# A change to a kernel

A Trainium2 kernel in Tile for eight cores. Each change is traced through the code before it is run; then its result is given, and at the end why.

## The inputs

From the reference program:

~~~python
kernel_name = 'mk_adaln_ffn_d1_seqx_r8_f92179'
_drawn_inputs = setup_float32
def setup_float32(seed: int=0):
    np.random.seed(seed)
    _w = jnp.asarray
    def _rec_inputs():
        import jax
        import jax.numpy as jnp
        _rk = jax.random.key(0)
        x = 7.22e-05 + 1 * jax.random.normal(jax.random.fold_in(_rk, 1), (16, 128, 256), jnp.float32)
        _lenS = 128 - jax.random.randint(jax.random.fold_in(_rk, 7), (16,), 0, max(1, 128 // 4) + 1, jnp.int32)
        _lenS2 = 128 - jax.random.randint(jax.random.fold_in(_rk, 8), (16,), 0, max(1, 128 // 4) + 1, jnp.int32)
        cond_2048 = jax.random.bernoulli(jax.random.fold_in(_rk, 11), 0.5063, (16, 256)).astype(jnp.float32)
        return (x, cond_2048)
    x, cond_2048 = _rec_inputs()
    def _L0_cond_setup():
        import jax, jax.numpy as jnp
        import numpy as np
        NH = 8
        NEG = -1e+30
        key = jax.random.key(0)
        k1, k2, k3, k4 = jax.random.split(key, 4)
        B, D, T = (4, 128, 256)
        x = jax.random.normal(k1, (B, D, T), dtype=jnp.float32)
        mask = jax.random.randint(k2, (B, T), 0, 2).astype(jnp.float32)
        lim = float(np.sqrt(6.0 / (D + D)))
        Wq = jax.random.uniform(k3, (D, D), dtype=jnp.float32, minval=-lim, maxval=lim)
        Wo = jax.random.uniform(k4, (D, D), dtype=jnp.float32, minval=-lim, maxval=lim)
        return {'x': x, 'mask': mask, 'Wq': Wq, 'Wo': Wo}
    _L0_cond_all = _L0_cond_setup()
    _L0_cond_in = {k: v for k, v in _L0_cond_all.items() if k in ('Wq', 'Wo')}
    del _L0_cond_all
    def _L0_ffn_setup():
        import jax, jax.numpy as jnp
        import numpy as np
        B, S, H, I, E = (2, 256, 256, 176, 8)
        TOP_K = 2
        key = jax.random.key(0)
        k0, k1, k2, k3, k4 = jax.random.split(key, 5)
        scale = float(np.sqrt(2.0 / (H + I)))
        return {'hidden_states': jax.random.normal(k0, (B, S, H), dtype=jnp.float32), 'router_w': jax.random.normal(k1, (E, H), dtype=jnp.float32) * H ** (-0.5), 'gate_w': jax.random.normal(k2, (E, I, H), dtype=jnp.float32) * scale, 'up_w': jax.random.normal(k3, (E, I, H), dtype=jnp.float32) * scale, 'down_w': jax.random.normal(k4, (E, H, I), dtype=jnp.float32) * scale}
    _L0_ffn_all = _L0_ffn_setup()
    _L0_ffn_in = {k: v for k, v in _L0_ffn_all.items() if k in ('router_w', 'gate_w', 'up_w', 'down_w')}
    del _L0_ffn_all
    return {'x': x, 'cond_2048': cond_2048, 'L0_cond_Wq': _L0_cond_in['Wq'], 'L0_cond_Wo': _L0_cond_in['Wo'], 'L0_ffn_router_w': _L0_ffn_in['router_w'], 'L0_ffn_gate_w': _L0_ffn_in['gate_w'], 'L0_ffn_up_w': _L0_ffn_in['up_w'], 'L0_ffn_down_w': _L0_ffn_in['down_w']}
def setup_float32(seed=0):
    import zlib
    import numpy as np
    out = dict(_drawn_inputs(seed))
    spreads = {}
    factors = {}
    for name, (base, spread) in spreads.items():
        noise = np.random.default_rng([zlib.crc32(name.encode()), seed]).standard_normal(out[name].shape)
        drawn = base * np.exp(spread * noise) if base else spread * noise
        out[name] = jnp.asarray(drawn.astype(out[name].dtype))
    for name, factor in factors.items():
        out[name] = (out[name] * factor).astype(out[name].dtype)
    return out
def setup_inputs():
    return {k: jnp.asarray(v).astype(jnp.bfloat16) for k, v in setup_float32(0).items()}
~~~

## The kernel

This version passes the check below.

~~~python
import numpy as np
import concourse.bass as bass
from concourse import mybir
from concourse.masks import make_identity
from concourse.replica_groups import get_cc_xor_peer_info
F32, BF16, U32 = mybir.dt.float32, mybir.dt.bfloat16, mybir.dt.uint32
ACTF = mybir.ActivationFunctionType
ALU = mybir.AluOpType
ET = mybir.EngineType
NEG = 1.0e30
E, I, H, NH, DK = 8, 176, 256, 8, 16
NJ = E * I // 128
def input_shard_spec():
    c = ("core_a", "core_b", "hbm")
    return {"x": (c, None, None), "cond_2048": (c, None)}
def consts():
    sel = np.zeros((E, E * I), np.float32)
    for e in range(E):
        sel[e, e * I:(e + 1) * I] = NEG
    return sel
def kernel(tc, ins, outs):
    nc = tc.nc
    import ml_dtypes
    x, mask = ins["x"], ins["cond_2048"]
    out = outs[0]
    cdram = nc.inline_tensor(consts().astype(ml_dtypes.bfloat16), name="kconst")
    with tc.tile_pool(name="sb", bufs=1) as sb, \
         tc.tile_pool(name="wk", bufs=3) as wk, \
         tc.tile_pool(name="pt", bufs=4) as ptp, \
         tc.tile_pool(name="psS", bufs=2, space=bass.MemoryType.PSUM) as psS, \
         tc.tile_pool(name="psC", bufs=1, space=bass.MemoryType.PSUM) as psC, \
         tc.tile_pool(name="psY", bufs=1, space=bass.MemoryType.PSUM) as psY, \
         tc.tile_pool(name="psW", bufs=2, space=bass.MemoryType.PSUM) as psW, \
         nc.allow_low_precision("bf16 operands"), \
         tc.manual_schedule(engines={ET.PE, ET.Activation, ET.DVE, ET.SP, ET.Pool}):
        xs = sb.tile([128, 2, 256], BF16, name="xs")
        mbc = sb.tile([128, 2, 256], BF16, name="mbc")
        wq = sb.tile([128, 128], BF16, name="wq")
        wo = sb.tile([128, 128], BF16, name="wo")
        rw = sb.tile([E, 256], BF16, name="rw")
        sel = sb.tile([128, E * I], BF16, name="sel")
        gT = sb.tile([128, 2, E * I], BF16, name="gT")
        uT = sb.tile([128, 2, E * I], BF16, name="uT")
        wdr = sb.tile([128, E, 2, I], BF16, name="wdr")
        wd = sb.tile([128, 2, E, I], BF16, name="wd")
        dT = sb.tile([128, NJ, 256], BF16, name="dT")
        ident = sb.tile([128, 128], BF16, name="ident")
        nc.sync.dma_start(out=wq[:], in_=ins["L0_cond_Wq"][:, :])
        nc.scalar.dma_start(out=xs[:, 0, :], in_=x[0, :, :])
        nc.sync.dma_start(out=mbc[:], in_=mask[:, :].partition_broadcast(128))
        nc.sync.dma_start(out=xs[:, 1, :], in_=x[1, :, :])
        nc.sync.dma_start(out=wo[:], in_=ins["L0_cond_Wo"][:, :])
        make_identity(nc, ident[:])
        nc.gpsimd.dma_start(out=rw[:], in_=ins["L0_ffn_router_w"][:, :])
        nc.gpsimd.dma_start(out=wdr[:], in_=ins["L0_ffn_down_w"][:, :, :].rearrange("e (p a) i -> p e a i", a=2))
        nc.gpsimd.memset(sel[:], 0.0)
        nc.gpsimd.dma_start(out=sel[0:E, :], in_=cdram[:, :])
        nc.sync.dma_start_transpose(out=gT[:], in_=ins["L0_ffn_gate_w"][:, :, :].rearrange("e i h -> (e i) h"))
        nc.sync.dma_start_transpose(out=uT[:], in_=ins["L0_ffn_up_w"][:, :, :].rearrange("e i h -> (e i) h"))
        zz = sb.tile([128, 128], BF16, name="zz")
        wqp = sb.tile([128, NH, 32], BF16, name="wqp")
        c128 = sb.tile([128, NH], BF16, name="c128")
        onesb = sb.tile([128, NH], BF16, name="onesb")
        nc.vector.memset(zz[:], 0.0)
        nc.vector.memset(wqp[:], 0.0)
        nc.vector.memset(c128[:], 1.0 / 128)
        nc.vector.memset(onesb[:], 1.0)
        iota = sb.tile([128, E], F32, name="iota")
        nc.gpsimd.iota(iota[:], [[1, E]], base=0, channel_multiplier=0, allow_small_or_imprecise_dtypes=True)
        oh = [sb.tile([128, 128], BF16, name=f"oh{b}") for b in range(2)]
        for b in range(2):
            nc.gpsimd.memset(oh[b][:], 0.0)
        for a in range(2):
            nc.gpsimd.tensor_copy(wd[:, a], wdr[:, :, a, :])
        for a in range(2):
            nc.sync.dma_start_transpose(out=dT[:, :, a * 128:(a + 1) * 128], in_=wd[:, a, :, :].rearrange("p e i -> p (e i)"))
        def bank(pool, name, dt=F32, banks=1):
            n = banks * (512 if dt == F32 else 1024)
            return pool.tile([128, n], dt, name=name)
        def wtile(dt=F32):
            return bank(psW, "w", dt)
        warm = bank(psY, "py")
        def warmup(n):
            for _ in range(n):
                nc.tensor.matmul(warm[:, 0:128], lhsT=zz[:], rhs=zz[:], start=True, stop=True, skip_group_check=True)
        T = lambda name, shp, dt=BF16: [sb.tile(shp, dt, name=f"{name}{b}") for b in range(2)]
        xm, nm, nxm, XT, rm = (T(n, s) for n, s in (("xm", [128, 256]), ("nm", [128, 256]), ("nxm", [128, 256]), ("XT", [128, 2, 128]), ("rm", [128, 128])))
        VM, ndl, cx, cT, y = (T(n, s) for n, s in (("VM", [128, 2, NH, 17]), ("ndl", [128, NH]), ("cx", [128, 2, NH, 16]), ("cT", [128, 256]), ("y", [128, 256])))
        wfac = T("wfac", [128, 1], F32)
        qT = [T(f"qT{b}", [128, 256]) for b in range(2)]
        woT = sb.tile([128, 128], BF16, name="woT")
        rT = sb.tile([128, 2, E], BF16, name="rT")
        hgw = lambda g: wqp[:, g * 4:(g + 1) * 4, :].rearrange("p h d -> p (h d)")
        pqs, pvs, pcs, Ps = {}, {}, {}, {}
        def qmm(b, g):
            pqs[b, g] = bank(psC, "pc") if (b, g) == (0, 1) else wtile()
            nc.tensor.matmul(pqs[b, g][:, 0:256], lhsT=hgw(g), rhs=xs[:, b, :], start=True, stop=True)
        def qcp(b, g):
            nc.vector.tensor_tensor(out=qT[b][g][:], in0=pqs[b, g][:, 0:256], in1=mbc[:, b, :], op=ALU.mult)
        def xmul(b):
            nc.vector.tensor_tensor(out=xm[b][:], in0=xs[:, b, :], in1=mbc[:, b, :], op=ALU.mult)
        def vmm(b):
            pv = wtile()[:, 0:272].rearrange("p (k h c) -> p k h c", k=2, c=17)
            for k in range(2):
                ks = slice(k * 128, (k + 1) * 128)
                nc.tensor.matmul(pv[:, k, :, 0:16], lhsT=xm[b][:, ks], rhs=wqp[:, :, 0:16], start=True, stop=True, skip_group_check=True)
                nc.tensor.matmul(pv[:, k, :, 16], lhsT=mbc[:, b, ks], rhs=c128[:], start=True, stop=True, skip_group_check=True)
            pvs[b] = pv
        def vcp(b):
            nc.vector.tensor_copy(VM[b][:], pvs[b])
        def uniform(b):
            junk = wk.tile([128, 256], BF16, name="junk")
            nx = wk.tile([128, 1], F32, name="nx")
            nd = wk.tile([128, 1], F32, name="nd")
            nc.vector.scalar_tensor_tensor(out=junk[:], in0=mbc[:, b, :], scalar=1.0, in1=xs[:, b, :], op0=ALU.subtract, op1=ALU.mult, accum_out=nx[:])
            nc.vector.tensor_scalar(out=nm[b][:], in0=mbc[:, b, :], scalar1=1.0, scalar2=None, op0=ALU.subtract, op1=ALU.add, accum_out=nd[:])
            nc.vector.tensor_scalar(out=nxm[b][:], in0=nm[b][:], scalar1=nx[:, 0:1], scalar2=None, op0=ALU.mult)
            nc.vector.tensor_scalar(out=ndl[b][:], in0=onesb[:], scalar1=nd[:, 0:1], scalar2=1.0 / 128, op0=ALU.mult, op1=ALU.mult)
        def smm(b, h2):
            g, hl = h2 // 2, (h2 % 2) * 2
            pS = bank(psS, "pS", banks=2)
            for k in range(2):
                for d in range(2):
                    r = 32 * (hl + d)
                    nc.tensor.matmul(pS[:, d * 512 + k * 256:d * 512 + (k + 1) * 256], lhsT=qT[b][g][r:r + 32, k * 128:(k + 1) * 128],
                                     rhs=qT[b][g][r:r + 32, :], start=True, stop=True)
            Ps[b, h2] = pS
        def ex(b, h2):
            P = ptp.tile([128, 2, 2, 256], BF16, name="P")
            nc.scalar.activation(P[:].rearrange("p d k q -> p (d k q)"), Ps[b, h2][:], ACTF.Exp, scale=0.25)
            Ps[b, h2] = P
        def ctx(b, h2):
            if h2 == 0:
                pcs[b] = bank(psC, "pc")[:].rearrange("p (a f) -> p a f", a=2)[:, :, 0:136].rearrange("p a (h c) -> p a h c", c=17)
            for d in range(2):
                h = h2 * 2 + d
                for qt in range(2):
                    for k in range(2):
                        nc.tensor.matmul(pcs[b][:, qt, h, :], lhsT=Ps[b, h2][:, d, k, qt * 128:(qt + 1) * 128], rhs=VM[b][:, k, h, :],
                                         start=(h == 0 and qt == 0 and k == 0), stop=False, skip_group_check=True)
        def init(b):
            for qt in range(2):
                qs = slice(qt * 128, (qt + 1) * 128)
                nc.tensor.matmul(pcs[b][:, qt, :, 0:16], lhsT=nxm[b][:, qs], rhs=wqp[:, :, 0:16], start=False, stop=False, skip_group_check=True)
                nc.tensor.matmul(pcs[b][:, qt, :, 16], lhsT=nm[b][:, qs], rhs=ndl[b][:], start=False, stop=False, skip_group_check=True)
        def norm(b, g):
            rc = wk.tile([128, 2, 4, 1], F32, name="rc")
            hs = slice(g * 4, (g + 1) * 4)
            nc.vector.reciprocal(rc[:], pcs[b][:, :, hs, 16:17])
            nc.vector.tensor_tensor(out=cx[b][:, :, hs, :], in0=pcs[b][:, :, hs, 0:16], in1=rc[:].to_broadcast([128, 2, 4, 16]), op=ALU.mult)
        def cpy(b, out, in_):
            if b:
                nc.scalar.copy(out, in_)
            else:
                nc.vector.tensor_copy(out, in_)
        pX, pr, v8s = {}, {}, {}
        M = T("M", [128, E])
        def rproj(b):
            if b:
                pX[b] = bank(psS, "pS", banks=2)
                pm = pX[b][:, 0:8]
                pr[b] = pX[b][:, 512:520]
            else:
                pm = bank(psY, "py")[:, 0:8]
            for qt in range(2):
                nc.tensor.matmul(pm, lhsT=cx[b][:, qt].rearrange("p h c -> p (h c)"), rhs=rT[:, qt, :], start=(qt == 0), stop=(qt == 1))
            nc.vector.tensor_copy(M[b][:], pm)
        def ctrans(b):
            pT = bank(psC, "pc", BF16) if b else wtile(BF16)
            for qt in range(2):
                nc.tensor.transpose(pT[:, qt * 128:(qt + 1) * 128], cx[b][:, qt].rearrange("p h c -> p (h c)"), ident[:])
            cpy(b, cT[b][:], pT[:, 0:256])
        def rlog(b):
            if not b:
                pr[b] = wtile()[:, 0:8]
            nc.tensor.matmul(pr[b], lhsT=woT[:], rhs=M[b][:], start=True, stop=True)
            v8 = v8s[b] = wk.tile([128, 8], F32, name="v8")
            nc.vector.max(out=v8[:], in_=pr[b])
        def rarg(b):
            i8 = wk.tile([128, 8], U32, name="i8")
            nc.vector.max_index(out=i8[:], in_max=v8s[b][:], in_values=pr[b])
            nc.vector.tensor_scalar(out=oh[b][:, 0:E], in0=iota[:], scalar1=i8[:, 0:1], scalar2=1.0, op0=ALU.is_equal, op1=ALU.subtract)
        def oproj(b):
            pXb = pX[b][:, 128:384] if b else wtile()[:, 0:256]
            for tt in range(2):
                nc.tensor.matmul(pXb[:, tt * 128:(tt + 1) * 128], lhsT=cT[b][:, tt * 128:(tt + 1) * 128], rhs=woT[:], start=True, stop=True, skip_group_check=True)
            cpy(b, XT[b][:].rearrange("p a e -> p (a e)"), pXb)
        def rmask(b):
            pO = bank(psC, "pc", BF16) if b else bank(psY, "py", BF16)
            nc.tensor.transpose(pO[:, 0:128], oh[b][:], ident[:])
            nc.vector.tensor_copy(rm[b][:], pO[:, 0:128])
        def weight(b):
            dz = wk.tile([128, 1], F32, name="dz")
            nc.vector.tensor_tensor(out=dz[:], in0=v8s[b][:, 0:1], in1=v8s[b][:, 1:2], op=ALU.subtract)
            th = wk.tile([128, 1], F32, name="th")
            nc.scalar.activation(th[:], dz[:], ACTF.Tanh, scale=0.5)
            nc.vector.tensor_scalar(out=wfac[b][:], in0=th[:], scalar1=1.0, scalar2=0.5, op0=ALU.add, op1=ALU.mult)
        CH = [list(range(j, min(j + 2, NJ))) for j in range(0, NJ, 2)]
        gus, acts, pys, wide = {}, {}, {}, {}
        def gu(b, c):
            if (b, c) in ((0, 2), (1, 0), (1, 2)):
                wide[0] = bank(psS, "pS", banks=2)
                t = wide[0][:, 0:512]
            elif (b, c) in ((0, 3), (1, 1), (1, 3)):
                t = wide[0][:, 512:1024]
            else:
                t = wtile()[:]
            g = gus[b, c] = t.rearrange("p (n s t) -> p n s t", s=2, t=128)
            for d, j in enumerate(CH[c]):
                sl = slice(j * 128, (j + 1) * 128)
                for tt in range(2):
                    for s, W in ((0, gT), (1, uT)):
                        nc.tensor.matmul(g[:, d, s, :], lhsT=W[:, tt, sl], rhs=XT[b][:, tt, :],
                                         start=(d == 0 and tt == 0 and s == 0), stop=(s == 1 and tt == 1), skip_group_check=True)
        def msk(b, c):
            for d, j in enumerate(CH[c]):
                nc.tensor.matmul(gus[b, c][:, d, 0, :], lhsT=sel[:, j * 128:(j + 1) * 128], rhs=rm[b][:], start=False, stop=True, skip_group_check=True)
        def act(b, c):
            n, g = len(CH[c]), gus[b, c]
            t = wk.tile([128, 2, 128], F32, name="t")
            nc.scalar.activation(t[:, 0:n], g[:, 0:n, 0, :], ACTF.Silu)
            a = acts[b, c] = wk.tile([128, 2, 128], BF16, name="a")
            nc.vector.tensor_tensor(out=a[:, 0:n], in0=t[:, 0:n], in1=g[:, 0:n, 1, :], op=ALU.mult)
        def down(b, c):
            if c == 0:
                pys[b] = bank(psY, "py")
            for d, j in enumerate(CH[c]):
                nc.tensor.matmul(pys[b][:, 0:256], lhsT=acts[b, c][:, d, :], rhs=dT[:, j, :], start=(j == 0), stop=(j == NJ - 1))
        def fin(b):
            nc.vector.scalar_tensor_tensor(out=y[b][:].rearrange("p (q a) -> p a q", a=2), in0=pys[b][:, 0:256].rearrange("p (a q) -> p a q", a=2), scalar=wfac[b][:, 0:1],
                                           in1=xs[:, b, :].rearrange("p (q a) -> p a q", a=2), op0=ALU.mult, op1=ALU.add)
        warmup(18)
        pw = wtile(BF16)
        nc.tensor.transpose(pw[:, 0:128], wq[:], ident[:])
        nc.vector.tensor_copy(wqp[:, :, 0:16], pw[:, 0:128].rearrange("p (h d) -> p h d", h=NH))
        warmup(5)
        qmm(0, 0)
        qmm(0, 1)
        warmup(2)
        xmul(0)
        qcp(0, 0)
        vmm(0)
        warmup(1)
        smm(0, 0)
        ex(0, 0)
        qcp(0, 1)
        smm(0, 1)
        ex(0, 1)
        vcp(0)
        warmup(3)
        pw = wtile(BF16)
        nc.tensor.transpose(pw[:, 0:128], wo[:], ident[:])
        for tt in range(2):
            nc.tensor.transpose(pw[:, 128 + tt * 8:136 + tt * 8], rw[:, tt * 128:(tt + 1) * 128], ident[0:E, 0:E])
        nc.vector.tensor_copy(woT[:], pw[:, 0:128])
        nc.vector.tensor_copy(rT[:], pw[:, 128:144].rearrange("p (g e) -> p g e", g=2))
        xmul(1)
        qmm(1, 0)
        qmm(1, 1)
        qcp(1, 0)
        warmup(2)
        smm(0, 2)
        ex(0, 2)
        uniform(0)
        ctx(0, 0)
        warmup(5)
        vmm(1)
        smm(0, 3)
        ex(0, 3)
        ctx(0, 1)
        qcp(1, 1)
        init(0)
        norm(0, 0)
        vcp(1)
        warmup(4)
        smm(1, 0)
        ex(1, 0)
        ctx(0, 2)
        warmup(5)
        ctx(0, 3)
        norm(0, 1)
        smm(1, 1)
        ex(1, 1)
        rproj(0)
        ctrans(0)
        smm(1, 2)
        ex(1, 2)
        rlog(0)
        oproj(0)
        rarg(0)
        ctx(1, 0)
        smm(1, 3)
        ex(1, 3)
        gu(0, 0)
        rmask(0)
        uniform(1)
        ctx(1, 1)
        msk(0, 0)
        gu(0, 1)
        msk(0, 1)
        ctx(1, 2)
        init(1)
        norm(1, 0)
        gu(0, 2)
        msk(0, 2)
        act(0, 0)
        ctx(1, 3)
        norm(1, 1)
        act(0, 1)
        gu(0, 3)
        rproj(1)
        ctrans(1)
        msk(0, 3)
        rlog(1)
        act(0, 2)
        oproj(1)
        rarg(1)
        down(0, 0)
        down(0, 1)
        gu(0, 4)
        msk(0, 4)
        act(0, 3)
        rmask(1)
        down(0, 2)
        gu(0, 5)
        msk(0, 5)
        act(0, 4)
        gu(1, 0)
        down(0, 3)
        msk(1, 0)
        act(0, 5)
        gu(1, 1)
        down(0, 4)
        msk(1, 1)
        weight(0)
        act(1, 0)
        down(0, 5)
        fin(0)
        gu(1, 2)
        msk(1, 2)
        act(1, 1)
        down(1, 0)
        gu(1, 3)
        msk(1, 3)
        weight(1)
        act(1, 2)
        down(1, 1)
        gu(1, 4)
        msk(1, 4)
        act(1, 3)
        down(1, 2)
        gu(1, 5)
        msk(1, 5)
        act(1, 4)
        down(1, 3)
        act(1, 5)
        down(1, 4)
        down(1, 5)
        fin(1)
        recv = [sb.tile([128, 8, 256], BF16, name=f"recv{b}") for b in range(2)]
        ov = out[:, :, :].rearrange("(r b) p t -> b p r t", r=8)
        with tc.collective(replica_groups=[list(range(8))], shared_outs=[recv[0][:], recv[1][:]], sems=2) as cc:
            for b in range(2):
                slot = cc.sems[b]
                for arm in tc.SwitchCoreId([ET.Pool, ET.SP], n=128):
                    r = arm.logical % 8
                    if r:
                        info = get_cc_xor_peer_info(arm.logical, r, node_id_4=arm.node_id_4)
                        cc.remote_dma(recv[b][:, r], y[b][:], remote_sem=slot, pid=info.peer_pid, routing_id=info.peer_routing_id,
                                      dma_engine_mask=info.peer_dma_mask)
                    else:
                        n = sum(bin(get_cc_xor_peer_info(arm.logical + q, q, node_id_4=arm.node_id_4).peer_dma_mask).count("1") for q in range(1, 8))
                        if b == 0:
                            cc.wait_entry_barrier(synchronizes=[recv[0][:], recv[1][:]])
                        nc.sync.dma_start(out=ov[b, :, 0], in_=y[b][:])
                        cc.wait_inc(slot, n, acquire=[recv[b][:]])
                        nc.sync.dma_start(out=ov[b, :, 1:8], in_=recv[b][:, 1:8])
~~~

## The check

Each version is built for the chip and then run in the instruction-level simulator with its race detector on. The run must end, and the outputs must be finite and agree with the reference within bounds. A version can fail by a data race, a semaphore race, a deadlock, NaN or inf, wrong values, a read of memory that it has not written, or a refusal by the build. The simulator fills memory that was never written with NaN and refuses most reads of bytes that still belong to an earlier tile. Tile gives a tile its slot at its first write; tiles of one tag take their slots in the order in which the code first writes them, while other ready work may be reordered; a deadlock over slots is found when the kernel is built. The race detector takes semaphore waits and drains, with what follows from them, as order. Queue order serves between TensorE's matmuls and transposes, except in the row-tile case below; on another engine it does not order a compute instruction's write after an earlier compute instruction's read, whatever the distance. It also counts as data races, when nothing orders them, two engines on one PSUM bank and 32-partition quadrant, reads included; two matmuls from different row tiles of one tiling mode into one bank and quadrant; and two Pool instructions in which different Q7 cores both read or both write the same 16 partitions, the cores being counted from each operand's start partition. A wait on an engine's compute instruction covers its earlier compute instructions. Most reads of SBUF or PSUM bytes last written under another tensor's name are refused, padding included.

## Change 1, to the kernel above

~~~diff
--- before.py
+++ after.py
@@ -55,8 +55,9 @@
         nc.gpsimd.dma_start(out=wdr[:], in_=ins["L0_ffn_down_w"][:, :, :].rearrange("e (p a) i -> p e a i", a=2))
         nc.gpsimd.memset(sel[:], 0.0)
         nc.gpsimd.dma_start(out=sel[0:E, :], in_=cdram[:, :])
-        nc.sync.dma_start_transpose(out=gT[:], in_=ins["L0_ffn_gate_w"][:, :, :].rearrange("e i h -> (e i) h"))
-        nc.sync.dma_start_transpose(out=uT[:], in_=ins["L0_ffn_up_w"][:, :, :].rearrange("e i h -> (e i) h"))
+        for lo, hi in ((0, 768), (768, E * I)):
+            for W, n in ((gT, "gate"), (uT, "up")):
+                nc.sync.dma_start_transpose(out=W[:, :, lo:hi], in_=ins[f"L0_ffn_{n}_w"][:, :, :].rearrange("e i h -> (e i) h")[lo:hi])
         zz = sb.tile([128, 128], BF16, name="zz")
         wqp = sb.tile([128, NH, 32], BF16, name="wqp")
         c128 = sb.tile([128, NH], BF16, name="c128")
@@ -125,9 +126,14 @@
                     nc.tensor.matmul(pS[:, d * 512 + k * 256:d * 512 + (k + 1) * 256], lhsT=qT[b][g][r:r + 32, k * 128:(k + 1) * 128],
                                      rhs=qT[b][g][r:r + 32, :], start=True, stop=True)
             Ps[b, h2] = pS
-        def ex(b, h2):
+        def ex(b, h2, split=False):
             P = ptp.tile([128, 2, 2, 256], BF16, name="P")
-            nc.scalar.activation(P[:].rearrange("p d k q -> p (d k q)"), Ps[b, h2][:], ACTF.Exp, scale=0.25)
+            s = Ps[b, h2][:].rearrange("p (d k q) -> p d k q", d=2, k=2)
+            if split:
+                for k in range(2):
+                    nc.scalar.activation(P[:, :, k, :], s[:, :, k, :], ACTF.Exp, scale=0.25)
+            else:
+                nc.scalar.activation(P[:], s, ACTF.Exp, scale=0.25)
             Ps[b, h2] = P
         def ctx(b, h2):
             if h2 == 0:
@@ -143,16 +149,10 @@
                 qs = slice(qt * 128, (qt + 1) * 128)
                 nc.tensor.matmul(pcs[b][:, qt, :, 0:16], lhsT=nxm[b][:, qs], rhs=wqp[:, :, 0:16], start=False, stop=False, skip_group_check=True)
                 nc.tensor.matmul(pcs[b][:, qt, :, 16], lhsT=nm[b][:, qs], rhs=ndl[b][:], start=False, stop=False, skip_group_check=True)
-        def norm(b, g):
-            rc = wk.tile([128, 2, 4, 1], F32, name="rc")
-            hs = slice(g * 4, (g + 1) * 4)
-            nc.vector.reciprocal(rc[:], pcs[b][:, :, hs, 16:17])
-            nc.vector.tensor_tensor(out=cx[b][:, :, hs, :], in0=pcs[b][:, :, hs, 0:16], in1=rc[:].to_broadcast([128, 2, 4, 16]), op=ALU.mult)
-        def cpy(b, out, in_):
-            if b:
-                nc.scalar.copy(out, in_)
-            else:
-                nc.vector.tensor_copy(out, in_)
+        def norm(b):
+            rc = wk.tile([128, 2, NH, 1], F32, name="rc")
+            nc.vector.reciprocal(rc[:], pcs[b][:, :, :, 16:17])
+            nc.vector.tensor_tensor(out=cx[b][:], in0=pcs[b][:, :, :, 0:16], in1=rc[:].to_broadcast([128, 2, NH, 16]), op=ALU.mult)
         pX, pr, v8s = {}, {}, {}
         M = T("M", [128, E])
         def rproj(b):
@@ -161,7 +161,7 @@
                 pm = pX[b][:, 0:8]
                 pr[b] = pX[b][:, 512:520]
             else:
-                pm = bank(psY, "py")[:, 0:8]
+                pm = wtile()[:, 0:8]
             for qt in range(2):
                 nc.tensor.matmul(pm, lhsT=cx[b][:, qt].rearrange("p h c -> p (h c)"), rhs=rT[:, qt, :], start=(qt == 0), stop=(qt == 1))
             nc.vector.tensor_copy(M[b][:], pm)
@@ -169,7 +169,7 @@
             pT = bank(psC, "pc", BF16) if b else wtile(BF16)
             for qt in range(2):
                 nc.tensor.transpose(pT[:, qt * 128:(qt + 1) * 128], cx[b][:, qt].rearrange("p h c -> p (h c)"), ident[:])
-            cpy(b, cT[b][:], pT[:, 0:256])
+            nc.vector.tensor_copy(cT[b][:], pT[:, 0:256])
         def rlog(b):
             if not b:
                 pr[b] = wtile()[:, 0:8]
@@ -184,7 +184,7 @@
             pXb = pX[b][:, 128:384] if b else wtile()[:, 0:256]
             for tt in range(2):
                 nc.tensor.matmul(pXb[:, tt * 128:(tt + 1) * 128], lhsT=cT[b][:, tt * 128:(tt + 1) * 128], rhs=woT[:], start=True, stop=True, skip_group_check=True)
-            cpy(b, XT[b][:].rearrange("p a e -> p (a e)"), pXb)
+            nc.vector.tensor_copy(XT[b][:].rearrange("p a e -> p (a e)"), pXb)
         def rmask(b):
             pO = bank(psC, "pc", BF16) if b else bank(psY, "py", BF16)
             nc.tensor.transpose(pO[:, 0:128], oh[b][:], ident[:])
@@ -236,14 +236,13 @@
         warmup(5)
         qmm(0, 0)
         qmm(0, 1)
-        warmup(2)
+        warmup(3)
+        qcp(0, 0)
         xmul(0)
-        qcp(0, 0)
+        smm(0, 0)
+        ex(0, 0, True)
+        qcp(0, 1)
         vmm(0)
-        warmup(1)
-        smm(0, 0)
-        ex(0, 0)
-        qcp(0, 1)
         smm(0, 1)
         ex(0, 1)
         vcp(0)
@@ -258,99 +257,99 @@
         qmm(1, 0)
         qmm(1, 1)
         qcp(1, 0)
-        warmup(2)
         smm(0, 2)
         ex(0, 2)
         uniform(0)
         ctx(0, 0)
-        warmup(5)
         vmm(1)
+        warmup(7)
         smm(0, 3)
         ex(0, 3)
         ctx(0, 1)
         qcp(1, 1)
         init(0)
-        norm(0, 0)
         vcp(1)
-        warmup(4)
+        warmup(5)
         smm(1, 0)
         ex(1, 0)
         ctx(0, 2)
-        warmup(5)
+        warmup(8)
+        uniform(1)
         ctx(0, 3)
-        norm(0, 1)
+        norm(0)
         smm(1, 1)
         ex(1, 1)
+        warmup(8)
         rproj(0)
         ctrans(0)
         smm(1, 2)
         ex(1, 2)
+        warmup(3)
         rlog(0)
         oproj(0)
         rarg(0)
         ctx(1, 0)
+        init(1)
+        warmup(4)
         smm(1, 3)
         ex(1, 3)
+        ctx(1, 1)
         gu(0, 0)
         rmask(0)
-        uniform(1)
-        ctx(1, 1)
+        gu(0, 1)
         msk(0, 0)
-        gu(0, 1)
         msk(0, 1)
         ctx(1, 2)
-        init(1)
-        norm(1, 0)
         gu(0, 2)
         msk(0, 2)
         act(0, 0)
         ctx(1, 3)
-        norm(1, 1)
-        act(0, 1)
+        norm(1)
         gu(0, 3)
+        msk(0, 3)
         rproj(1)
         ctrans(1)
-        msk(0, 3)
         rlog(1)
-        act(0, 2)
+        act(0, 1)
         oproj(1)
         rarg(1)
         down(0, 0)
-        down(0, 1)
+        act(0, 2)
         gu(0, 4)
         msk(0, 4)
+        down(0, 1)
+        rmask(1)
         act(0, 3)
-        rmask(1)
-        down(0, 2)
         gu(0, 5)
         msk(0, 5)
+        down(0, 2)
         act(0, 4)
         gu(1, 0)
+        msk(1, 0)
         down(0, 3)
-        msk(1, 0)
         act(0, 5)
         gu(1, 1)
+        msk(1, 1)
         down(0, 4)
-        msk(1, 1)
         weight(0)
         act(1, 0)
+        gu(1, 2)
+        msk(1, 2)
         down(0, 5)
         fin(0)
-        gu(1, 2)
-        msk(1, 2)
         act(1, 1)
-        down(1, 0)
         gu(1, 3)
         msk(1, 3)
+        down(1, 0)
         weight(1)
         act(1, 2)
-        down(1, 1)
         gu(1, 4)
         msk(1, 4)
+        down(1, 1)
         act(1, 3)
-        down(1, 2)
         gu(1, 5)
         msk(1, 5)
+        down(1, 2)
         act(1, 4)
         down(1, 3)
         act(1, 5)
~~~

### Trace

1. The diff, hunk by hunk.
   - Loads: the gate and up transposes are cut at row 768 into `W[:, :, lo:hi]`, four SP transposes in place of two.
   - `ex`: gains `split`. It reads `pS` as [128,2,2,256], and the split form writes `P[:, :, k, :]` in two activations.
   - `norm`: all eight heads at once, `rc` is [128,2,8,1]. `cpy` is removed.
   - `rproj(0)`: tile moves from tag `py` to tag `w`.
   - `ctrans`, `oproj`: the b=1 copies go from ScalarE to VectorE.
   - Call list: reordered over tags `w`, `pS`, `pc`, `py`, `P`, `a`. More warmups are added, running later, on `warm` (tag `py`).

2. Transposes. The trips are (0,768) for gate and up, then (768,1408) for gate and up. The source is rows `[lo:hi]` of a [1408,256] view, so [768,256] then [640,256]. The destinations are [128,2,768] and [128,2,640], with a middle step of 1408 elements.
   - Is a sliced destination sound? The `dT` load already writes `dT[:, :, a * 128:(a + 1) * 128]`, a last-dim slice with a larger middle step, which gives the element mapping out[p, j, r] = in[r, 128j+p].
   - The Trainium skill's DMA page asks for 2-byte elements, partition dim in multiples of 16 and 32-byte SBUF alignment. 768 and 640 are multiples of 16; 768·2 = 1536 = 48·32 and 1408·2 = 2816 = 88·32, so the sizes and steps fit.
   - Coverage: 768+640 = 1408, so nothing is left unwritten. Block 5 is 640:768 and block 6 is 768:896, so no `gu` block straddles the cut.
   - All transposes, the `dT` ones included, are issued from SP, one stream, so the two-stream corruption does not arise.

3. `ex` split. `smm` writes k=0 to both banks, then k=1 to both banks: column `d * 512 + k * 256`. The first split activation reads `s[:, :, 0, :]`, columns 0:256 and 512:768, which share banks with the k=1 matmuls. Could ScalarE read a bank while PE still writes k=1? By byte range alone it could. Tile, however, serializes two engines on one bank within a tensor, and all four matmuls precede `ex` in the code, so the first activation waits for all four.
   - Values: `pS` is laid out d·512 + k·256 + q, exactly `(d k q)`, and `P` has the same dims. k=0 and k=1 cover all of `P`.
   - The unsplit form passes three free dims, contiguous on both sides, the same elements as before.
   - The row tiles d=0 and d=1 write separate banks; k=0 and k=1 of one d share a row tile.

4. `norm`. `pcs[b][:, :, :, 16:17]` is [128,2,8,1] and matches `rc`; `cx[b]` is [128,2,8,16] and matches `in0` and the broadcast. There is one PSUM tensor input, `in0`, while `rc` is in SBUF. `norm(0)` follows `ctx(0, 3)` and `init(0)`; `norm(1)` follows `ctx(1, 3)` and `init(1)`. No call with two arguments remains and `cpy` has no caller left.

5. Accumulation with the moved `init(1)`. It now runs after `ctx(1, 0)` rather than `ctx(1, 2)`. Only the h=0, qt=0, k=0 matmul has start. Heads 0 and 1 then have bits set, and `init` adds there. Heads 2 to 7 have clear bits, so `init` overwrites and later `ctx` calls add. `init` does not start the bank, so no partial sum is lost. `nxm[1]`, `nm[1]`, `ndl[1]` come from `uniform(1)`, now placed before `ctx(0, 3)`, so their writes precede the reads.

6. Tag `py`, one slot. Does a late warmup return to `warm` after its slot has gone to another tile? `rproj(0)` no longer takes `py`, so the next `py` tile is `rmask(0)`. The late warmups are 8 after `ex(1, 1)`, 3 after `ex(1, 2)` and 4 after `init(1)`. All precede `rmask(0)`. Leaving `rproj(0)` on `py` would have put it before the last two; the move to `w` removes that. Then `pys[0]` needs the `rm[0]` copy, and `pys[1]` at `down(1, 0)` needs `fin(0)`, which is above it.

7. Tag `w`, two slots, in first-write order:
   - wq pw, qmm(0,0), vmm(0), wo pw, qmm(1,0), qmm(1,1), vmm(1), rproj(0), ctrans(0), rlog(0), oproj(0), gu(0,0), gu(0,1), gu(0,4), gu(0,5), gu(1,4), gu(1,5).
   - vmm(1) needs `qcp(1, 0)`, which is above it. rproj(0) needs `qcp(1, 1)` and ctrans(0) needs `vcp(1)`, both above. rlog(0) needs the `M[0]` copy and oproj(0) the `cT[0]` copy. gu(0,0) needs the `XT[0]` copy, gu(0,1) `max_index` in `rarg(0)`.
   - gu(0,4) needs `act(0, 0)` and gu(0,5) `act(0, 1)`; both precede. gu(1,4) and gu(1,5) need `act(0, 4)` and `act(0, 5)`, both far above.
   Every release lies earlier in code order, so no cycle forms here.

8. Tag `pS`, two slots. smm(0,0) to smm(1,3) alternate, each needing the `ex` two back, and always above. gu(0,2) takes the slot of smm(1,2) after `ex(1, 2)`; rproj(1) that of smm(1,3). gu(1,0) needs `rarg(1)` and the `XT[1]` copy, above it. gu(1,2) needs `act(0, 2)` and `act(0, 3)`, also above. `wide[0]` is reset at (1,0) and (1,2) only after its pair (0,3), (1,1) has been taken.

9. Tag `pc`: qmm(0,1) is released by `qcp(0, 1)` before `ctx(0, 0)`; `pcs[0]` by `norm(0)` before `ctx(1, 0)`; `pcs[1]` by `norm(1)` before `ctrans(1)`; that by the `cT[1]` copy before `rmask(1)`.

10. SBUF rings. `P` has four slots: ex(1,0) needs ctx(0,0), and ex(1,3) needs ctx(0,3), both above. `a` has three: act(0,3) needs down(0,0); act(0,4) down(0,1); act(0,5) down(0,2); act(1,0) down(0,3); act(1,2) down(0,5); act(1,3) down(1,0); act(1,5) down(1,2). Each stands earlier, and each `down` follows its `act`. `v8` keeps only two tiles in three slots until `weight`.

11. Copies on VectorE. `XT[1]` reads `pX[1][:, 128:384]`, bank 0 of the tile, after both `oproj` matmuls; `rlog` uses bank 1. PSUM reads with an SBUF bf16 output are legal on VectorE. Does oproj's start clear `pm`? Only bits are cleared, and `pm` is complete before.

12. Reordered producers. `qcp(0, 0)` before `xmul(0)` needs only `pqs` and `mbc`. `vmm(0)` comes after `xmul(0)`. `msk(0, 0)` after `gu(0, 1)` adds in its own bank with bits still set, since gu(0,1)'s start clears another bank. `msk(1, 0)` follows the `rm[1]` copy in `rmask(1)`. The collective tail is unchanged and still follows `fin`.

13. Forecast: no fault was found. The riskiest new access is the first split activation, which shares banks with the k=1 score matmuls; the writes standing ahead of `ex` in `smm`, with Tile's per-bank dependency, close it. The strided transpose destination is the next risk, closed by the `dT` form and the alignment count. A pass is expected.

Verdict before the run: it passes the check (chance of passing: 90 in 100).

### Result

The version passed the check.

## Why change 1 passed

A near version deadlocked:

~~~text
concourse.bass_interp.DeadlockException: Deadlock detected!
Tile py_384 (needed by I-385, InstMatmult from kernel.py::166) is waiting for a slot of tag 'py' (without tag= or offset=, a tile's tag is its name) of pool 'psY' (bufs=1); all of that tag's slots are held by py_164.
If the tiles on a line above must be live at the same time, raise bufs= for their tag or give some of them another tag.
Core 0, ins I-386, InstMatmult from kernel.py::166 deadlocked waiting for instruction I-385, InstMatmult from kernel.py::166 to start in instruction I-386
[cut]
~~~

From that version to this one:

~~~diff
--- before.py
+++ after.py
@@ -162,5 +162,5 @@
                 pr[b] = pX[b][:, 512:520]
             else:
-                pm = bank(psY, "py")[:, 0:8]
+                pm = wtile()[:, 0:8]
             for qt in range(2):
                 nc.tensor.matmul(pm, lhsT=cx[b][:, qt].rearrange("p h c -> p (h c)"), rhs=rT[:, qt, :], start=(qt == 0), stop=(qt == 1))
~~~

Tag `py` has one slot, and `warm` is a tile of that tag, kept for every `warmup` call. PE runs its instructions in code order under the manual schedule, and `warm` gives the slot back only after the last warmup. The change adds warmups after `ex(1, 1)`, after `ex(1, 2)` and after `init(1)`. `rproj(0)` stands between the first two of these. In the near version it still takes `bank(psY, "py")[:, 0:8]`; its first matmul then waits for a slot that warmups written later still need. The message says this: `py_384`, needed by an `InstMatmult`, waits while "all of that tag's slots are held by py_164", and the next matmul waits on that one to start. That `py_384` is the tile of `rproj(0)` and `py_164` is `warm` follows from the one line that differs.

`pm = wtile()[:, 0:8]` keeps this right: the next `py` tile becomes `rmask(0)`, after `warmup(4)`, the last one. The move lengthens tag `w`, yet each tile there waits on a release earlier in the code: `rproj(0)` on `qcp(1, 1)`, `ctrans(0)` on `vcp(1)`. In the kernel before the change the `py` line was safe because `warmup(5)` before `ctx(0, 3)` was the last warmup and preceded `rproj(0)`.

The deciding rule, one slot freed only after its holder's last access, comes from the code and the message.

The trace in hindsight. The forecast was right. Step 6 decided it: it placed the three late warmups around `rproj(0)` and named the move to `w` as what removes the cycle. Step 13 still ranked the split activation and the transposes as the riskiest accesses, above this slot.

In step 8 gu(0,2) takes the slot of smm(1,2) and rproj(1) that of smm(1,3). `wide[0]` is first set at (0,2); it is replaced at (1,0) after (0,3) has taken its half, and at (1,2) after (1,1) has.

Steps 9 and 10 recount correctly as well. The pass settles the sliced transpose destination of step 2 for the simulator; on the chip it was not run.

To carry over. When a change adds later uses of a long-lived tile in a tag with one slot, check that no other tile of that tag is first written between its uses; here each `warmup` call extends the life of `warm`.
